# A change to a kernel

A Trainium2 kernel in Tile for eight cores. Each change is traced through the code before it is run; then its result is given, and at the end why.

## The inputs

From the reference program:

~~~python
kernel_name = 'mk_seq_preln_d1_jaxref_r4_29c9e0'
_drawn_inputs = setup_float32
def setup_float32(seed: int=0):
    np.random.seed(seed)
    _w = jnp.asarray
    def _L0_attn_setup():
        import jax, jax.numpy as jnp
        import numpy as np
        NUM_HEADS = 16
        def _l2_normalize_complex(z):
            n = jnp.sqrt(jnp.sum(jnp.abs(z) ** 2, axis=-1, keepdims=True))
            return z / n
        key = jax.random.key(0)
        k1, k2, k3, k4 = jax.random.split(key, 4)
        B, S, D = (4, 1024, 512)
        scale = 1.0 / np.sqrt(D)
        return {'x': jax.random.normal(k1, (B, S, D), dtype=jnp.float32), 'W_q': jax.random.normal(k2, (D, D), dtype=jnp.float32) * scale, 'W_kv': jax.random.normal(k3, (D, D), dtype=jnp.float32) * scale, 'W_o': jax.random.normal(k4, (D, D), dtype=jnp.float32) * scale}
    _L0_attn_in = _L0_attn_setup()
    def _L0_ffn_setup():
        import jax, jax.numpy as jnp
        import numpy as np
        B, S, H, I = (1, 64, 512, 1536)
        def _quantized_matmul(x, w, scale):
            wq = w.astype(jnp.float8_e4m3fn).astype(x.dtype)
            y = jnp.einsum('bsi,io->bso', x, wq)
            return y * scale
        key = jax.random.key(0)
        ks = jax.random.split(key, 7)
        return {'x': jax.random.normal(ks[0], (B, S, H), dtype=jnp.float32), 'gate_w': jax.random.normal(ks[1], (H, I), dtype=jnp.float32) * 0.02, 'up_w': jax.random.normal(ks[2], (H, I), dtype=jnp.float32) * 0.02, 'down_w': jax.random.normal(ks[3], (I, H), dtype=jnp.float32) * 0.02, 'gate_scale': jax.random.uniform(ks[4], (I,), dtype=jnp.float32, minval=0.5, maxval=1.5), 'up_scale': jax.random.uniform(ks[5], (I,), dtype=jnp.float32, minval=0.5, maxval=1.5), 'down_scale': jax.random.uniform(ks[6], (H,), dtype=jnp.float32, minval=0.5, maxval=1.5)}
    _L0_ffn_in = _L0_ffn_setup()
    _d = {'L0_attn_x': _L0_attn_in['x'], 'L0_attn_W_q': _L0_attn_in['W_q'], 'L0_attn_W_kv': _L0_attn_in['W_kv'], 'L0_attn_W_o': _L0_attn_in['W_o'], 'L0_ffn_gate_w': _L0_ffn_in['gate_w'], 'L0_ffn_up_w': _L0_ffn_in['up_w'], 'L0_ffn_down_w': _L0_ffn_in['down_w'], 'L0_ffn_gate_scale': _L0_ffn_in['gate_scale'], 'L0_ffn_up_scale': _L0_ffn_in['up_scale'], 'L0_ffn_down_scale': _L0_ffn_in['down_scale']}
    _x0 = _d['L0_attn_x']
    _d['L0_attn_x'] = jax.random.normal(jax.random.fold_in(jax.random.key(0), 1), (4, 512, 512), dtype=_x0.dtype)
    del _x0
    return _d
def setup_float32(seed=0):
    import zlib
    import numpy as np
    out = dict(_drawn_inputs(seed))
    spreads = {}
    factors = {}
    for name, (base, spread) in spreads.items():
        noise = np.random.default_rng([zlib.crc32(name.encode()), seed]).standard_normal(out[name].shape)
        drawn = base * np.exp(spread * noise) if base else spread * noise
        out[name] = jnp.asarray(drawn.astype(out[name].dtype))
    for name, factor in factors.items():
        out[name] = (out[name] * factor).astype(out[name].dtype)
    return out
def setup_inputs():
    return {k: jnp.asarray(v).astype(jnp.bfloat16) for k, v in setup_float32(0).items()}
~~~

## The kernel

This version passes the check below.

~~~python
import numpy as np
from concourse import mybir
from concourse.libnrt import (
    PhysicalAddress,
    get_dma_mask_from_physical,
    logical_to_physical_core_id,
)
BF = mybir.dt.bfloat16
F32 = mybir.dt.float32
U16 = mybir.dt.uint16
I32 = mybir.dt.int32
ACTF = mybir.ActivationFunctionType
ALU = mybir.AluOpType
AB = ("core_a", "core_b")
ALL = ("core_a", "core_b", "hbm")
def input_shard_spec():
    return {
        "L0_attn_x": (AB, "hbm", None),
        "L0_attn_W_q": (ALL, None),
        "L0_attn_W_o": (ALL, None),
        "L0_ffn_gate_w": ("hbm", AB),
        "L0_ffn_up_w": ("hbm", AB),
        "L0_ffn_down_w": (AB, "hbm"),
        "L0_ffn_down_scale": ("hbm",),
    }
def _bf16(a):
    import ml_dtypes
    return np.ascontiguousarray(a.astype(ml_dtypes.bfloat16))
def _constants():
    n = np.arange(32)
    re = np.zeros((32, 16))
    im = np.zeros((32, 16))
    g_rr = np.zeros((16, 32))
    g_ii = np.zeros((16, 32))
    g_x = np.zeros((16, 32))
    alt = (-1.0) ** n
    re[:, 0] = 1 / np.sqrt(32)
    im[:, 0] = alt / np.sqrt(32)
    g_rr[0] = 1 / 32
    g_ii[0] = alt / 32
    for j in range(1, 16):
        c = np.cos(2 * np.pi * j * n / 32)
        s = np.sin(2 * np.pi * j * n / 32)
        re[:, j] = np.sqrt(2 / 32) * c
        im[:, j] = -np.sqrt(2 / 32) * s
        g_rr[j] = c / 32
        g_ii[j] = -c / 32
        g_x[j] = -s / 32
    fwd = np.zeros((128, 128))
    for h in range(4):
        for r, m in enumerate((re, im)):
            fwd[h * 32 : h * 32 + 32, r * 64 + h * 16 : r * 64 + h * 16 + 16] = m
    inv = np.zeros((128, 3, 128))
    for h in range(4):
        for half in range(2):
            r = slice(half * 64 + h * 16, half * 64 + h * 16 + 16)
            for t, g in enumerate((g_rr, g_ii, g_x)):
                inv[r, t, h * 32 : h * 32 + 32] = g
    ones = np.kron(np.eye(8), np.ones((16, 16)))
    return _bf16(np.concatenate([np.eye(128), fwd, ones, inv.reshape(128, 384)], axis=1))
def _phys(arm, rank):
    lg = arm.logical - arm.logical % 8 + rank
    return logical_to_physical_core_id(lg, arm.node_id_4 & 1, trn_type="TRN2")
def _mask(arm, src, dst):
    return get_dma_mask_from_physical(_phys(arm, src), _phys(arm, dst))
def _send(cc, arm, dst, out_ap, in_ap, sem):
    pa = PhysicalAddress.from_phys(_phys(arm, dst), node_id=arm.node_id_4)
    cc.remote_dma(
        out_ap,
        in_ap,
        remote_sem=sem,
        pid=pa.pnc,
        routing_id=pa.rid,
        dma_engine_mask=_mask(arm, arm.logical % 8, dst),
    )
def kernel(tc, ins, outs):
    nc = tc.nc
    x_d, wq_d, wkv_d, wo_d = (ins["L0_attn_" + k] for k in ("x", "W_q", "W_kv", "W_o"))
    gw_d, uw_d, dw_d = (ins["L0_ffn_" + k] for k in ("gate_w", "up_w", "down_w"))
    gs_d, us_d, ds_d = (ins["L0_ffn_" + k] for k in ("gate_scale", "up_scale", "down_scale"))
    out = outs[0]
    const_d = nc.inline_tensor(_constants(), name="const_tab")
    ET = mybir.EngineType
    with (
        tc.sbuf_pool(name="w", bufs=1) as wp,
        tc.sbuf_pool(name="work", bufs=2) as sp,
        tc.psum_pool(name="pt", bufs=2) as pt,
        tc.psum_pool(name="pa", bufs=4) as pa,
        tc.psum_pool(name="po", bufs=1) as po,
        tc.manual_schedule(engines={ET.PE, ET.Activation, ET.DVE, ET.SP, ET.Pool}),
    ):
        qall, oall = (wp.tile([128, 8, 256], BF, name=n) for n in ("qall", "oall"))
        gall = [wp.tile([128, 8, 256], BF, name=f"gall{j}") for j in range(3)]
        uall = [wp.tile([128, 8, 256], BF, name=f"uall{j}") for j in range(3)]
        dall = wp.tile([128, 8, 768], BF, name="dall")
        carry = wp.tile([128, 4], F32, name="carry")
        yall = [wp.tile([128, 8, w], BF, name=f"yall{i}") for i, w in enumerate((512, 256, 256))]
        x_sb = wp.tile([128, 2, 512], BF, name="x_sb")
        const = wp.tile([128, 768], BF, name="const")
        raw = {k: wp.tile([128, 768], BF, name="raw_" + k) for k in "gud"}
        wraw = {k: wp.tile([64, 512], BF, name="w_" + k) for k in ("q", "o")}
        wkv_sb = wp.tile([128, 4, 512], BF, name="wkv_sb")
        dsc = wp.tile([128, 256], BF, name="dsc")
        scl = wp.tile([24, 128], BF, name="scl")
        ident, fwd, ones = const[:, 0:128], const[:, 128:256], const[:, 256:384]
        inv = const[:, 384:768].rearrange("p (t n) -> p t n", t=3)
        nc.sync.dma_start(out=x_sb[:, 0, :], in_=x_d[0, 0:128, :])
        nc.scalar.dma_start(out=const[:, 0:256], in_=const_d[:, 0:256])
        nc.sync.dma_start(out=x_sb[:, 1, :], in_=x_d[0, 128:256, :])
        nc.gpsimd.dma_start(out=wraw["q"][:], in_=wq_d[:, :])
        nc.scalar.dma_start(out=wkv_sb[:], in_=wkv_d[:, :].rearrange("(c p) d -> p c d", p=128))
        nc.gpsimd.dma_start(out=wraw["o"][:], in_=wo_d[:, :])
        nc.sync.dma_start(out=raw["g"][:].rearrange("p (k i) -> p k i", k=2), in_=gw_d[:, :].rearrange("(k p) i -> p k i", p=128))
        nc.scalar.preload_act_table_set("natural_log_exp_and_others")
        warm = wp.tile([128, 512], BF, name="warm")
        zero = wp.tile([128, 4], F32, name="zero")
        eps = wp.tile([128, 1], F32, name="eps")
        nc.vector.memset(warm[:], 0.0)
        nc.vector.memset(zero[:], 0.0)
        nc.vector.memset(eps[:], 1e-5)
        def warmup(n, pool=po, tag="o1"):
            ps = pool.tile([128, 512], F32, tag=tag, name="warm_ps")
            for k in range(n):
                nc.tensor.matmul(ps[:], lhsT=warm[:, 0:128], rhs=warm[:], start=k == 0, stop=k == n - 1)
        warmup(6)
        cc_cm = tc.collective(
            replica_groups=[list(range(8))],
            shared_outs=[qall[:], oall[:], dall[:], carry[:], *(t[:] for t in (*gall, *uall, *yall))],
            sems=14,
        )
        with cc_cm as cc:
            def gather(dst, src, i):
                inc = cc.remote_dma_broadcast_einops(
                    dst, src, remote_sem=cc.sems[i], repeat="R p f -> S p R f"
                )
                cc.wait_inc(cc.sems[i], inc, acquire=[dst])
            st = wp.tile([128, 2, 6], F32, name="st1")
            mv = wp.tile([128, 2, 2], F32, name="mv1")
            rs = wp.tile([128, 2], F32, name="rs1")
            xn = wp.tile([128, 2, 512], BF, name="xn1")
            xnT = wp.tile([128, 4, 256], BF, name="xnT")
            def stats(i):
                nc.vector.bn_stats(out=st[:, i, :], in_=x_sb[:, i, :])
                nc.vector.bn_aggr(out=mv[:, i, :], in_=st[:, i, :])
                nc.scalar.activation(out=rs[:, i : i + 1], in_=mv[:, i, 1:2], func=ACTF.Ln, bias=eps[:])
                nc.scalar.activation(out=rs[:, i : i + 1], in_=rs[:, i : i + 1], func=ACTF.Exp, scale=-0.5)
            def apply(i):
                nc.vector.tensor_scalar(
                    out=xn[:, i, :], in0=x_sb[:, i, :], scalar1=mv[:, i, 0:1], scalar2=rs[:, i : i + 1],
                    op0=ALU.subtract, op1=ALU.mult,
                )
                ps = pt.tile([128, 4, 128], BF, tag="tp", name="tp")
                for k in range(4):
                    nc.tensor.transpose(ps[:, k, :], xn[:, i, k * 128 : (k + 1) * 128], ident)
                return ps
            wsh = {k: wp.tile([128, 256], BF, name="wsh_" + k) for k in wraw}
            def prep(k, tag, evac):
                if k == "o":
                    ps = po.tile([128, 4, 64], BF, tag=tag, name="ps_wo")
                    for m in range(4):
                        nc.tensor.transpose(ps[:, m, :], wraw[k][:, m * 128 : (m + 1) * 128], ident[0:64, 0:64])
                else:
                    ps = po.tile([128, 4, 64], F32, tag=tag, name="ps_w")
                    for m in range(4):
                        nc.tensor.matmul(
                            ps[:, m, :].rearrange("p (r f) -> p r f", r=2),
                            lhsT=wraw[k][:, m * 128 : (m + 1) * 128],
                            rhs=fwd[0:64, :].rearrange("p (r f) -> p r f", r=2)[:, :, 0:32],
                            start=True,
                            stop=True,
                        )
                evac(out=wsh[k][:], in_=ps[:].rearrange("p a b -> p (a b)"))
            wkvT = wp.tile([128, 4, 512], BF, name="wkvT")
            def prep_kv(m, evac):
                ps = pa.tile([128, 2, 2, 2, 64], F32, tag="acc", name="ps_w")
                for c in range(4):
                    nc.tensor.matmul(
                        ps[:, c // 2, :, c % 2, :],
                        lhsT=wkv_sb[:, c, m * 128 : (m + 1) * 128],
                        rhs=fwd.rearrange("p (r f) -> p r f", r=2),
                        start=True,
                        stop=True,
                    )
                evac(out=wkvT[:, m, :], in_=ps[:].rearrange("p a b c d -> p (a b c d)"))
            stats(0)
            prep("q", "o0", nc.scalar.copy)
            gather(qall[:], wsh["q"][:], 1)
            nc.gpsimd.dma_start(out=const[:, 256:768], in_=const_d[:, 256:768])
            nc.gpsimd.dma_start(out=raw["u"][:].rearrange("p (k i) -> p k i", k=2), in_=uw_d[:, :].rearrange("(k p) i -> p k i", p=128))
            nc.gpsimd.dma_start(out=raw["d"][:].rearrange("p (j n) -> p j n", j=3), in_=dw_d[:, :].rearrange("(j p) n -> p j n", p=128))
            nc.gpsimd.dma_start(out=dsc[:], in_=ds_d[:].unsqueeze(0).to_broadcast([128, 256]))
            nc.gpsimd.dma_start(out=scl[0:12, :], in_=gs_d[:].rearrange("(c p) -> c p", p=128))
            nc.gpsimd.dma_start(out=scl[12:24, :], in_=us_d[:].rearrange("(c p) -> c p", p=128))
            warmup(1)
            nc.vector.bn_stats(out=st[:, 1, :], in_=x_sb[:, 1, :])
            t0 = apply(0)
            nc.vector.bn_aggr(out=mv[:, 1, :], in_=st[:, 1, :])
            nc.scalar.activation(out=rs[:, 1:2], in_=mv[:, 1, 1:2], func=ACTF.Ln, bias=eps[:])
            nc.scalar.activation(out=rs[:, 1:2], in_=rs[:, 1:2], func=ACTF.Exp, scale=-0.5)
            nc.vector.tensor_copy(out=xnT[:, :, 0:128], in_=t0[:])
            prep_kv(0, nc.scalar.copy)
            prep_kv(1, nc.scalar.copy)
            t1 = apply(1)
            prep_kv(2, nc.vector.tensor_copy)
            nc.scalar.copy(out=xnT[:, :, 128:256], in_=t1[:])
            prep_kv(3, nc.vector.tensor_copy)
            prep("o", "o0", nc.scalar.copy)
            gather(oall[:], wsh["o"][:], 2)
            warmup(3)
            qt = {k: [wp.tile([128, 768], BF, name=n + k) for n in ("ex_", "mg_", "t_", "q_")] for k in "gud"}
            def quantize(k, step):
                ex, mg, t, q = qt[k]
                eng = nc.vector if k == "g" else nc.gpsimd
                if step == 0:
                    nc.vector.tensor_scalar(
                        out=ex[:].bitcast(U16), in0=raw[k][:].bitcast(U16), scalar1=0x7F80, scalar2=None, op0=ALU.bitwise_and
                    )
                elif step == 1:
                    nc.vector.tensor_scalar(
                        out=mg[:], in0=ex[:], scalar1=2.0**-6, scalar2=24.0, op0=ALU.max, op1=ALU.mult
                    )
                elif step == 2:
                    eng.tensor_tensor(out=t[:], in0=raw[k][:], in1=mg[:], op=ALU.add)
                elif step == 3:
                    o, a, b = q[:], t[:], mg[:]
                    if k != "d":
                        o = o.rearrange("p (j k i) -> p j k i", j=3, k=2)
                        a, b = (v.rearrange("p (k j i) -> p j k i", j=3, k=2) for v in (a, b))
                    eng.tensor_tensor(out=o, in0=a, in1=b, op=ALU.subtract)
                else:
                    q3 = q[:].rearrange("p (j n) -> p j n", j=3)
                    eng.tensor_tensor(
                        out=q3, in0=q3, in1=dsc[:].unsqueeze(1).to_broadcast([128, 3, 256]), op=ALU.mult
                    )
            def gather_gu(which, j):
                dst, k, sem = (gall, "g", 4) if which == 0 else (uall, "u", 7)
                gather(dst[j][:], qt[k][3][:, j * 256 : (j + 1) * 256], sem + j)
            wqT = wp.tile([128, 2, 8, 128], BF, name="wqT")
            def repack(g):
                nc.vector.tensor_copy(
                    out=wqT[:, g, :, :].rearrange("p a (r f) -> p a r f", r=4),
                    in_=qall[:, 4 * g : 4 * g + 4, :].rearrange("p r (a f) -> p a r f", a=8),
                )
            def project(kind, g):
                ps = pa.tile([128, 2, 256], F32, tag="acc", name="ps")
                for r in range(2):
                    for k in range(4):
                        f0 = g * 256 + r * 128
                        lhsT = wkvT[:, k, f0 : f0 + 128] if kind == "kv" else wqT[:, g, 2 * k + r, :]
                        nc.tensor.matmul(ps[:, r, :], lhsT=lhsT, rhs=xnT[:, k, :], start=k == 0, stop=k == 3)
                sq = sp.tile([128, 2, 256], BF, tag="sq", name="sq")
                nc.scalar.activation(out=sq[:], in_=ps[:], func=ACTF.Square)
                return ps, sq
            def norms(sq):
                pn = pt.tile([128, 256], F32, tag="tp", name="pn")
                for r in range(2):
                    nc.tensor.matmul(pn[:], lhsT=ones, rhs=sq[:, r, :], start=r == 0, stop=r == 1)
                ln = sp.tile([128, 256], F32, tag="ln", name="ln")
                rn = sp.tile([128, 256], F32, tag="rn", name="rn")
                nc.scalar.activation(out=ln[:], in_=pn[:], func=ACTF.Ln)
                nc.scalar.activation(out=rn[:], in_=ln[:], func=ACTF.Exp, scale=-0.5)
                return rn
            tot = wp.tile([128, 4], F32, name="tot")
            kn = [wp.tile([128, 2, 256], BF, name=f"kn{g}") for g in range(2)]
            cs = {(g, i): wp.tile([128, 2, 128], BF, name=f"cs{g}{i}") for g in range(2) for i in range(2)}
            qn = [wp.tile([128, 2, 256], BF, name=f"qn{g}") for g in range(2)]
            def keys(g, kv):
                rn = norms(kv[1])
                for r in range(2):
                    nc.vector.scalar_tensor_tensor(
                        out=kn[g][:, r, :], in0=kv[0][:, r, :], scalar=1.0, in1=rn[:],
                        op0=ALU.mult, op1=ALU.mult, accum_out=tot[:, 2 * g + r : 2 * g + r + 1],
                    )
            def queries(g, qp):
                rn = norms(qp[1])
                nc.vector.tensor_tensor(
                    out=qn[g][:], in0=qp[0][:], in1=rn[:].unsqueeze(1).to_broadcast([128, 2, 256]), op=ALU.mult
                )
            def scan(g, i):
                for r in range(2):
                    n = kn[g][:, r, i * 128 : (i + 1) * 128]
                    nc.vector.tensor_tensor_scan(
                        out=cs[g, i][:, r, :], data0=n, data1=n,
                        initial=cs[g, 0][:, r, 127:128] if i else 0.0, op0=ALU.add, op1=ALU.bypass,
                    )
            for step in range(2):
                for k in "ug":
                    quantize(k, step)
            repack(0)
            repack(1)
            quantize("u", 2)
            quantize("u", 3)
            kv0 = project("kv", 0)
            kv1 = project("kv", 1)
            quantize("g", 2)
            quantize("g", 3)
            gather_gu(0, 0)
            keys(0, kv0)
            q0 = project("q", 0)
            keys(1, kv1)
            q1 = project("q", 1)
            for arm in tc.SwitchCoreId([ET.Pool]):
                r = arm.logical % 8
                if r % 2 == 0:
                    _send(cc, arm, r + 1, carry[:], tot[:], cc.sems[3])
                    _send(cc, arm, r, carry[:], zero[:], cc.sems[3])
                m = _mask(arm, r - r % 2, r)
                cc.wait_inc(cc.sems[3], bin(m).count("1"), acquire=[carry[:]])
            gather_gu(1, 0)
            gather_gu(0, 1)
            scan(0, 0)
            scan(1, 0)
            quantize("d", 0)
            quantize("d", 1)
            quantize("d", 2)
            gather_gu(1, 1)
            quantize("d", 3)
            gather_gu(0, 2)
            quantize("d", 4)
            gather_gu(1, 2)
            gather(dall[:], qt["d"][3][:], 10)
            queries(0, q0)
            queries(1, q1)
            pss = pt.tile([128, 24], BF, tag="tp", name="pss")
            nc.tensor.transpose(pss[:], scl[:], ident[0:24, 0:24])
            scT = wp.tile([128, 24], F32, name="scT")
            nc.scalar.copy(out=scT[:], in_=pss[:])
            warmup(6)
            vT = [wp.tile([128, 2, 2, 128], BF, name=f"vT{i}") for i in range(2)]
            x1 = [wp.tile([128, 512], F32, name=f"x1_{i}") for i in range(2)]
            xn2T = [wp.tile([128, 4, 128], BF, name=f"xn2T{i}") for i in range(2)]
            wos, prods, vps = [None, None], {}, [None, None]
            def products(i, g):
                tk = slice(i * 128, (i + 1) * 128)
                c = cs[g, i]
                if i:
                    scan(g, 1)
                else:
                    for r in range(2):
                        nc.vector.tensor_scalar(
                            out=c[:, r, :], in0=c[:, r, :], scalar1=carry[:, g * 2 + r : g * 2 + r + 1],
                            scalar2=None, op0=ALU.add,
                        )
                pr = sp.tile([128, 2, 2, 128], BF, tag=f"pr{g}", name="pr")
                for a in range(2):
                    nc.vector.tensor_tensor(
                        out=pr[:, a, :, :], in0=c[:], in1=qn[g][:, a, tk].unsqueeze(1).to_broadcast([128, 2, 128]),
                        op=ALU.mult,
                    )
                prods[i, g] = pr
            def inverse(i, g):
                if g == 0:
                    vps[i] = [pa.tile([128, 2, 128], F32, tag="acc", name="ps_v") for _ in range(2)]
                pr = prods[i, g]
                for n, (a, b, t) in enumerate(((0, 0, 0), (1, 1, 1), (0, 1, 2), (1, 0, 2))):
                    for h in range(2):
                        rows = slice(h * 64, h * 64 + 64)
                        nc.tensor.matmul(
                            vps[i][h][:, g, :], lhsT=inv[rows, t, :], rhs=pr[rows, a, b, :], start=n == 0, stop=n == 3
                        )
            def evacuate_values(i, engs):
                for h in range(2):
                    engs[h](out=vT[i][:, h, :, :], in_=vps[i][h][:])
            def project_out(i):
                wos[i] = []
                for half in range(2):
                    w = slice(half * 256, half * 256 + 256)
                    ps = po.tile([128, 256], F32, tag=f"o{half}", name="ps_o")
                    nc.tensor.matmul(ps[:], lhsT=ident, rhs=x_sb[:, i, w], start=True, stop=False)
                    for n, (h, g) in enumerate(((0, 0), (0, 1), (1, 0), (1, 1))):
                        nc.tensor.matmul(
                            ps[:].rearrange("p (r f) -> p r f", r=4),
                            lhsT=vT[i][:, h, g, :],
                            rhs=oall[:].rearrange("p r (m f) -> p r m f", m=4)[:, 4 * half : 4 * half + 4, 2 * g + h, :],
                            start=False,
                            stop=n == 3,
                        )
                    wos[i].append(ps)
            def tiny(name, dt=F32):
                return sp.tile([128, 1], dt, tag=name, name=name)
            def newton_rsqrt(y, var):
                v, nh, sh, t = tiny("v"), tiny("nh"), tiny("sh", I32), tiny("t")
                nc.vector.tensor_scalar(out=v[:], in0=var, scalar1=1e-5, scalar2=None, op0=ALU.add)
                nc.vector.tensor_scalar(
                    out=sh[:], in0=v[:].bitcast(I32), scalar1=1, scalar2=None, op0=ALU.logical_shift_right
                )
                nc.vector.tensor_scalar(out=nh[:], in0=v[:], scalar1=-0.5, scalar2=None, op0=ALU.mult)
                nc.vector.tensor_scalar(
                    out=y.bitcast(I32), in0=sh[:], scalar1=-1.0, scalar2=float(0x5F3759DF), op0=ALU.mult, op1=ALU.add
                )
                for _ in range(3):
                    nc.vector.scalar_tensor_tensor(out=t[:], in0=y, scalar=nh[:], in1=y, op0=ALU.mult, op1=ALU.mult)
                    nc.vector.scalar_tensor_tensor(out=y, in0=t[:], scalar=1.5, in1=y, op0=ALU.add, op1=ALU.mult)
            def stats2(i):
                st, mv = sp.tile([128, 2, 6], F32, tag="st", name="st"), sp.tile([128, 2], F32, tag="mv", name="mv")
                y, nb = tiny("y"), tiny("nb")
                for h in range(2):
                    nc.vector.bn_stats(out=st[:, h, :], in_=wos[i][h][:])
                nc.vector.bn_aggr(out=mv[:], in_=st[:])
                if i == 0:
                    nc.scalar.activation(out=y[:], in_=mv[:, 1:2], func=ACTF.Ln, bias=eps[:])
                    nc.scalar.activation(out=y[:], in_=y[:], func=ACTF.Exp, scale=-0.5)
                else:
                    newton_rsqrt(y[:], mv[:, 1:2])
                nc.vector.scalar_tensor_tensor(
                    out=nb[:], in0=mv[:, 0:1], scalar=-1.0, in1=y[:], op0=ALU.mult, op1=ALU.mult
                )
                return mv, y, nb
            def apply2(i, mv, y, nb):
                xn = sp.tile([128, 512], BF, tag="xn2", name="xn2")
                nc.vector.tensor_scalar(
                    out=xn[:, 0:256], in0=wos[i][0][:], scalar1=mv[:, 0:1], scalar2=y[:], op0=ALU.subtract, op1=ALU.mult
                )
                nc.scalar.activation(out=xn[:, 256:512], in_=wos[i][1][:], func=ACTF.Identity, bias=nb[:], scale=y[:])
                return xn
            def keep_residual(i):
                for h in range(2):
                    nc.scalar.copy(out=x1[i][:, h * 256 : h * 256 + 256], in_=wos[i][h][:])
            def transpose2(i, xn, engs):
                for h in range(2):
                    ps = pt.tile([128, 2, 128], BF, tag="tp", name="tp2")
                    for k in range(2):
                        f0 = (2 * h + k) * 128
                        nc.tensor.transpose(ps[:, k, :], xn[:, f0 : f0 + 128], ident)
                    engs[h](out=xn2T[i][:, 2 * h : 2 * h + 2, :], in_=ps[:])
            fT = [wp.tile([128, 12, 128], BF, name=f"fT{i}") for i in range(2)]
            order = [(ab, j) for j in range(3) for ab in range(4)]
            def gate_up(i, pair):
                ps = pa.tile([128, 2, 2, 128], F32, tag="acc", name="ps_f")
                for q in range(2):
                    ab, j = order[2 * pair + q]
                    for w, wall in enumerate((gall, uall)):
                        for k in range(4):
                            h, kk = divmod(k, 2)
                            nc.tensor.matmul(
                                ps[:, q, w, :],
                                lhsT=wall[j][:, 2 * ab + h, kk * 128 : (kk + 1) * 128],
                                rhs=xn2T[i][:, k, :],
                                start=k == 0,
                                stop=k == 3,
                            )
                return ps
            def activate(i, pair, ps):
                for q in range(2):
                    ab, j = order[2 * pair + q]
                    c = 3 * ab + j
                    sg = sp.tile([128, 128], BF, tag=f"sg{q}", name="sg")
                    nc.scalar.activation(out=sg[:], in_=ps[:, q, 0, :], func=ACTF.Silu, scale=scT[:, c : c + 1])
                    nc.vector.scalar_tensor_tensor(
                        out=fT[i][:, 2 * pair + q, :], in0=ps[:, q, 1, :], scalar=scT[:, 12 + c : 13 + c], in1=sg[:],
                        op0=ALU.mult, op1=ALU.mult,
                    )
            def ffn_in(i, pair):
                activate(i, pair, gate_up(i, pair))
            def down(i, tag, half=None):
                ps = (pa if tag == "acc" else po).tile([128, 512], F32, tag=tag, name="ps_d")
                for n in range(12):
                    ab, j = order[n]
                    if half is None:
                        o, rhs = ps[:].rearrange("p (h n) -> p h n", h=2), dall[:, 2 * ab : 2 * ab + 2, j * 256 : (j + 1) * 256]
                    else:
                        o, rhs = ps[:, 0:256], dall[:, 2 * ab + half, j * 256 : (j + 1) * 256]
                    nc.tensor.matmul(o, lhsT=fT[i][:, n, :], rhs=rhs, start=n == 0, stop=n == 11)
                return ps
            def finish(ps, i, n, c0, width):
                w = slice(c0, c0 + width)
                mine = yall[n][:, 0, :]
                nc.vector.tensor_tensor(out=mine, in0=ps[:, :width], in1=x1[i][:, w], op=ALU.add)
                sem = cc.sems[11 + n]
                for arm in tc.SwitchCoreId([ET.Pool, ET.SP]):
                    r = arm.logical % 8
                    if r:
                        _send(cc, arm, 0, yall[n][:, r, :], mine, sem)
                    else:
                        inc = sum(bin(_mask(arm, k, 0)).count("1") for k in range(1, 8))
                        cc.wait_inc(sem, inc, acquire=[yall[n][:]])
                        nc.sync.dma_start(
                            out=out[:, :, :].rearrange("b (h i p) f -> p (b h) i f", h=2, i=2)[:, :, i, w],
                            in_=yall[n][:],
                        )
            products(0, 0)
            inverse(0, 0)
            products(0, 1)
            inverse(0, 1)
            evacuate_values(0, (nc.scalar.copy, nc.scalar.copy))
            products(1, 0)
            project_out(0)
            inverse(1, 0)
            warmup(2, pt, "tp")
            ln0 = stats2(0)
            products(1, 1)
            inverse(1, 1)
            warmup(3, pt, "tp")
            xn0 = apply2(0, *ln0)
            transpose2(0, xn0, (nc.vector.tensor_copy, nc.vector.tensor_copy))
            nc.scalar.preload_act_table_set("silu_and_others")
            evacuate_values(1, (nc.scalar.copy, nc.scalar.copy))
            ffn_in(0, 0)
            keep_residual(0)
            ffn_in(0, 1)
            project_out(1)
            p2 = gate_up(0, 2)
            ln1 = stats2(1)
            activate(0, 2, p2)
            xn1 = apply2(1, *ln1)
            keep_residual(1)
            for p in range(3, 6):
                ffn_in(0, p)
            transpose2(1, xn1, (nc.scalar.copy, nc.scalar.copy))
            ffn_in(1, 0)
            d0 = down(0, "acc")
            ffn_in(1, 1)
            finish(d0, 0, 0, 0, 512)
            for p in range(2, 6):
                ffn_in(1, p)
            finish(down(1, "o0", 0), 1, 1, 0, 256)
            finish(down(1, "o1", 1), 1, 2, 256, 256)
~~~

## The check

Each version is built for the chip and then run in the instruction-level simulator with its race detector on. The run must end, and the outputs must be finite and agree with the reference within bounds. A version can fail by a data race, a semaphore race, a deadlock, NaN or inf, wrong values, a read of memory that it has not written, or a refusal by the build. The simulator fills memory that was never written with NaN and refuses most reads of bytes that still belong to an earlier tile. Tile gives a tile its slot at its first write; tiles of one tag take their slots in the order in which the code first writes them, while other ready work may be reordered; a deadlock over slots is found when the kernel is built.

## Change 1, to the kernel above

~~~diff
--- before.py
+++ after.py
@@ -22,6 +22,7 @@
         "L0_ffn_up_w": ("hbm", AB),
         "L0_ffn_down_w": (AB, "hbm"),
         "L0_ffn_down_scale": ("hbm",),
+        "L0_ffn_up_scale": (AB,),
     }
 def _bf16(a):
     import ml_dtypes
@@ -101,7 +102,9 @@
         wraw = {k: wp.tile([64, 512], BF, name="w_" + k) for k in ("q", "o")}
         wkv_sb = wp.tile([128, 4, 512], BF, name="wkv_sb")
         dsc = wp.tile([128, 256], BF, name="dsc")
-        scl = wp.tile([24, 128], BF, name="scl")
+        scl = wp.tile([12, 128], BF, name="scl")
+        ush = wp.tile([128, 3], F32, name="ush")
+        ush_raw = wp.tile([128, 3], BF, name="ush_raw")
         ident, fwd, ones = const[:, 0:128], const[:, 128:256], const[:, 256:384]
         inv = const[:, 384:768].rearrange("p (t n) -> p t n", t=3)
         nc.sync.dma_start(out=x_sb[:, 0, :], in_=x_d[0, 0:128, :])
@@ -149,6 +152,8 @@
                     out=xn[:, i, :], in0=x_sb[:, i, :], scalar1=mv[:, i, 0:1], scalar2=rs[:, i : i + 1],
                     op0=ALU.subtract, op1=ALU.mult,
                 )
+                return turn(i)
+            def turn(i):
                 ps = pt.tile([128, 4, 128], BF, tag="tp", name="tp")
                 for k in range(4):
                     nc.tensor.transpose(ps[:, k, :], xn[:, i, k * 128 : (k + 1) * 128], ident)
@@ -189,8 +194,8 @@
             nc.gpsimd.dma_start(out=raw["u"][:].rearrange("p (k i) -> p k i", k=2), in_=uw_d[:, :].rearrange("(k p) i -> p k i", p=128))
             nc.gpsimd.dma_start(out=raw["d"][:].rearrange("p (j n) -> p j n", j=3), in_=dw_d[:, :].rearrange("(j p) n -> p j n", p=128))
             nc.gpsimd.dma_start(out=dsc[:], in_=ds_d[:].unsqueeze(0).to_broadcast([128, 256]))
-            nc.gpsimd.dma_start(out=scl[0:12, :], in_=gs_d[:].rearrange("(c p) -> c p", p=128))
-            nc.gpsimd.dma_start(out=scl[12:24, :], in_=us_d[:].rearrange("(c p) -> c p", p=128))
+            nc.gpsimd.dma_start(out=scl[:], in_=gs_d[:].rearrange("(c p) -> c p", p=128))
+            nc.gpsimd.dma_start(out=ush_raw[:], in_=us_d[:].rearrange("(j p) -> p j", p=128))
             warmup(1)
             nc.vector.bn_stats(out=st[:, 1, :], in_=x_sb[:, 1, :])
             t0 = apply(0)
@@ -200,14 +205,25 @@
             nc.vector.tensor_copy(out=xnT[:, :, 0:128], in_=t0[:])
             prep_kv(0, nc.scalar.copy)
             prep_kv(1, nc.scalar.copy)
-            t1 = apply(1)
+            nc.vector.tensor_scalar(
+                out=xn[:, 1, :], in0=x_sb[:, 1, :], scalar1=mv[:, 1, 0:1], scalar2=rs[:, 1:2],
+                op0=ALU.subtract, op1=ALU.mult,
+            )
             prep_kv(2, nc.vector.tensor_copy)
+            prep_kv(3, nc.vector.tensor_copy)
+            t1 = turn(1)
             nc.scalar.copy(out=xnT[:, :, 128:256], in_=t1[:])
-            prep_kv(3, nc.vector.tensor_copy)
             prep("o", "o0", nc.scalar.copy)
             gather(oall[:], wsh["o"][:], 2)
             warmup(3)
             qt = {k: [wp.tile([128, 768], BF, name=n + k) for n in ("ex_", "mg_", "t_", "q_")] for k in "gud"}
+            dus = wp.tile([128, 768], BF, name="dus")
+            def down_scales():
+                nc.vector.tensor_copy(out=ush[:], in_=ush_raw[:])
+                for j in range(3):
+                    nc.vector.tensor_scalar(
+                        out=dus[:, j * 256 : (j + 1) * 256], in0=dsc[:], scalar1=ush[:, j : j + 1], scalar2=None, op0=ALU.mult
+                    )
             def quantize(k, step):
                 ex, mg, t, q = qt[k]
                 eng = nc.vector if k == "g" else nc.gpsimd
@@ -228,10 +244,7 @@
                         a, b = (v.rearrange("p (k j i) -> p j k i", j=3, k=2) for v in (a, b))
                     eng.tensor_tensor(out=o, in0=a, in1=b, op=ALU.subtract)
                 else:
-                    q3 = q[:].rearrange("p (j n) -> p j n", j=3)
-                    eng.tensor_tensor(
-                        out=q3, in0=q3, in1=dsc[:].unsqueeze(1).to_broadcast([128, 3, 256]), op=ALU.mult
-                    )
+                    eng.tensor_tensor(out=q[:], in0=q[:], in1=dus[:], op=ALU.mult)
             def gather_gu(which, j):
                 dst, k, sem = (gall, "g", 4) if which == 0 else (uall, "u", 7)
                 gather(dst[j][:], qt[k][3][:, j * 256 : (j + 1) * 256], sem + j)
@@ -283,20 +296,23 @@
                         out=cs[g, i][:, r, :], data0=n, data1=n,
                         initial=cs[g, 0][:, r, 127:128] if i else 0.0, op0=ALU.add, op1=ALU.bypass,
                     )
-            for step in range(2):
-                for k in "ug":
-                    quantize(k, step)
+            quantize("g", 0)
+            quantize("g", 1)
             repack(0)
             repack(1)
-            quantize("u", 2)
-            quantize("u", 3)
             kv0 = project("kv", 0)
             kv1 = project("kv", 1)
+            quantize("u", 0)
+            quantize("u", 1)
+            quantize("u", 2)
             quantize("g", 2)
+            quantize("u", 3)
             quantize("g", 3)
             gather_gu(0, 0)
             keys(0, kv0)
             q0 = project("q", 0)
+            quantize("d", 0)
+            quantize("d", 1)
             keys(1, kv1)
             q1 = project("q", 1)
             for arm in tc.SwitchCoreId([ET.Pool]):
@@ -309,9 +325,7 @@
             gather_gu(1, 0)
             gather_gu(0, 1)
             scan(0, 0)
-            scan(1, 0)
-            quantize("d", 0)
-            quantize("d", 1)
+            down_scales()
             quantize("d", 2)
             gather_gu(1, 1)
             quantize("d", 3)
@@ -320,12 +334,13 @@
             gather_gu(1, 2)
             gather(dall[:], qt["d"][3][:], 10)
             queries(0, q0)
+            scan(1, 0)
             queries(1, q1)
-            pss = pt.tile([128, 24], BF, tag="tp", name="pss")
-            nc.tensor.transpose(pss[:], scl[:], ident[0:24, 0:24])
-            scT = wp.tile([128, 24], F32, name="scT")
+            pss = pt.tile([128, 12], BF, tag="tp", name="pss")
+            nc.tensor.transpose(pss[:], scl[:], ident[0:12, 0:12])
+            scT = wp.tile([128, 12], F32, name="scT")
             nc.scalar.copy(out=scT[:], in_=pss[:])
-            warmup(6)
+            warmup(9)
             vT = [wp.tile([128, 2, 2, 128], BF, name=f"vT{i}") for i in range(2)]
             x1 = [wp.tile([128, 512], F32, name=f"x1_{i}") for i in range(2)]
             xn2T = [wp.tile([128, 4, 128], BF, name=f"xn2T{i}") for i in range(2)]
@@ -350,7 +365,7 @@
                 prods[i, g] = pr
             def inverse(i, g):
                 if g == 0:
-                    vps[i] = [pa.tile([128, 2, 128], F32, tag="acc", name="ps_v") for _ in range(2)]
+                    vps[i] = [pt.tile([128, 2, 128], F32, tag="tp", name="ps_v") for _ in range(2)]
                 pr = prods[i, g]
                 for n, (a, b, t) in enumerate(((0, 0, 0), (1, 1, 1), (0, 1, 2), (1, 0, 2))):
                     for h in range(2):
@@ -426,34 +441,35 @@
             fT = [wp.tile([128, 12, 128], BF, name=f"fT{i}") for i in range(2)]
             order = [(ab, j) for j in range(3) for ab in range(4)]
             def gate_up(i, pair):
-                ps = pa.tile([128, 2, 2, 128], F32, tag="acc", name="ps_f")
-                for q in range(2):
-                    ab, j = order[2 * pair + q]
-                    for w, wall in enumerate((gall, uall)):
+                banks = []
+                for wall in (gall, uall):
+                    ps = pa.tile([128, 4, 128], F32, tag="acc", name="ps_f")
+                    banks.append(ps)
+                    for q in range(2):
+                        ab, j = order[2 * pair + q]
                         for k in range(4):
                             h, kk = divmod(k, 2)
                             nc.tensor.matmul(
-                                ps[:, q, w, :],
+                                ps[:, q, :],
                                 lhsT=wall[j][:, 2 * ab + h, kk * 128 : (kk + 1) * 128],
                                 rhs=xn2T[i][:, k, :],
                                 start=k == 0,
                                 stop=k == 3,
                             )
-                return ps
-            def activate(i, pair, ps):
+                return banks
+            def activate(i, pair, banks):
+                sg = sp.tile([128, 2, 128], BF, tag="sg", name="sg", bufs=3)
                 for q in range(2):
                     ab, j = order[2 * pair + q]
                     c = 3 * ab + j
-                    sg = sp.tile([128, 128], BF, tag=f"sg{q}", name="sg")
-                    nc.scalar.activation(out=sg[:], in_=ps[:, q, 0, :], func=ACTF.Silu, scale=scT[:, c : c + 1])
-                    nc.vector.scalar_tensor_tensor(
-                        out=fT[i][:, 2 * pair + q, :], in0=ps[:, q, 1, :], scalar=scT[:, 12 + c : 13 + c], in1=sg[:],
-                        op0=ALU.mult, op1=ALU.mult,
-                    )
+                    nc.scalar.activation(out=sg[:, q, :], in_=banks[0][:, q, :], func=ACTF.Silu, scale=scT[:, c : c + 1])
+                nc.vector.tensor_tensor(
+                    out=fT[i][:, 2 * pair : 2 * pair + 2, :], in0=banks[1][:, 0:2, :], in1=sg[:], op=ALU.mult
+                )
             def ffn_in(i, pair):
                 activate(i, pair, gate_up(i, pair))
             def down(i, tag, half=None):
-                ps = (pa if tag == "acc" else po).tile([128, 512], F32, tag=tag, name="ps_d")
+                ps = (pt if tag == "tp" else po).tile([128, 512], F32, tag=tag, name="ps_d")
                 for n in range(12):
                     ab, j = order[n]
                     if half is None:
@@ -482,33 +498,36 @@
             inverse(0, 0)
             products(0, 1)
             inverse(0, 1)
+            warmup(2)
             evacuate_values(0, (nc.scalar.copy, nc.scalar.copy))
             products(1, 0)
             project_out(0)
-            inverse(1, 0)
-            warmup(2, pt, "tp")
+            warmup(3, pa, "acc")
             ln0 = stats2(0)
-            products(1, 1)
-            inverse(1, 1)
-            warmup(3, pt, "tp")
             xn0 = apply2(0, *ln0)
             transpose2(0, xn0, (nc.vector.tensor_copy, nc.vector.tensor_copy))
             nc.scalar.preload_act_table_set("silu_and_others")
-            evacuate_values(1, (nc.scalar.copy, nc.scalar.copy))
-            ffn_in(0, 0)
+            p0 = gate_up(0, 0)
+            products(1, 1)
+            activate(0, 0, p0)
             keep_residual(0)
             ffn_in(0, 1)
+            inverse(1, 0)
+            inverse(1, 1)
+            evacuate_values(1, (nc.scalar.copy, nc.vector.tensor_copy))
+            ffn_in(0, 2)
             project_out(1)
-            p2 = gate_up(0, 2)
+            p3 = gate_up(0, 3)
             ln1 = stats2(1)
-            activate(0, 2, p2)
+            activate(0, 3, p3)
+            p4 = gate_up(0, 4)
             xn1 = apply2(1, *ln1)
+            activate(0, 4, p4)
             keep_residual(1)
-            for p in range(3, 6):
-                ffn_in(0, p)
-            transpose2(1, xn1, (nc.scalar.copy, nc.scalar.copy))
+            ffn_in(0, 5)
+            transpose2(1, xn1, (nc.scalar.copy, nc.vector.tensor_copy))
             ffn_in(1, 0)
-            d0 = down(0, "acc")
+            d0 = down(0, "tp")
             ffn_in(1, 1)
             finish(d0, 0, 0, 0, 512)
             for p in range(2, 6):
~~~

### Trace

1. Hunks in diff order.
 - `input_shard_spec`: up_scale sharded over `AB`.
 - `scl` shrinks to [12,128]; `ush` F32 [128,3] and `ush_raw` BF [128,3] are new.
 - `apply` is split, with `turn` doing the transposes (tag tp).
 - DMAs: `scl[:]` from gate scales; `ush_raw` from up scales.
 - `apply(1)` is unrolled; `turn(1)` moves after `prep_kv(3)`. `dus` and `down_scales` are new.
 - `quantize` step 4 multiplies by `dus`.
 - Quantize steps, `scan(1, 0)` and `down_scales()` are reordered.
 - `pss`, `scT` become 12 wide; warmup(9).
 - `vps` goes from acc to tp.
 - `gate_up` uses two acc banks; `activate` uses one `sg` [128,2,128] with bufs=3; `down` takes tp in place of acc.
 - The tail is reordered.

2. Do the up scales match the rows they multiply? Gate scales are unsharded: 1536 = 12·128. `down_w` is split on rows by `AB`, and `"(j p) n -> p j n", j=3` makes 384 local rows, so `AB` means four parts. `us_d` under the same `AB` has 384 entries, and `"(j p) -> p j"` yields [128,3]: entry (p,j) is local row 128j+p. `raw["d"]` places row 128j+p at partition p, columns 256j to 256j+255. `dus[:, j * 256 : (j + 1) * 256]` uses `ush[:, j : j + 1]`: j=0 columns 0–255, j=1 256–511, j=2 512–767. The scales line up.

3. Is the algebra preserved? The old product was silu(g·gs)·(u·us) times w·ds; the new one is silu(g·gs)·u times w·ds·us. `scT[:, 12 + c : 13 + c]` is gone from `activate`, so the scale is applied once. The extra rounding is `dus` to bf16, a relative 2^-8 at most per weight; this is of the size of roundings already present in `q_d` and `fT`.

4. Who writes `ush`, `dus`, `dsc` before their reads? `ush_raw` and `dsc` come from Pool DMAs in the load block. `down_scales()` copies `ush` and fills all 768 columns of `dus` on VectorE, in the code before `quantize("d", 4)`, which is after `quantize("d", 3)`. Tile tracks the RAW across engines. The scalar pointer is F32. The DMA has a 256-byte stride in its last dimension, so 384 descriptors of 2 bytes; the Trainium skill's DMA page calls such a last dimension one descriptor per element, slow but lowered. 384 descriptors is a small count. Whether the builder wants a flag for it cannot be seen in the print.

5. Transpose of 12 rows: input `scl[:]` [12,128], identity `ident[0:12, 0:12]`, output [128,12] BF. Twelve is even and the step is one, so each 2-byte pair fills one aligned PSUM word. `scT` is [128,12] and c = 3·ab+j runs 0 to 11, so every read is inside.

6. Front reorder. `xn[:, 1, :]` is written from `mv[:,1]` and `rs[:,1]`, both earlier in code. `turn(1)` then reads it; `t1` is the second tp tile, `t0` having been copied already. The four `prep_kv` tiles take four acc slots and each has its evacuation in the same call. `turn` is defined before the first `apply` call. Nothing open here.

7. Quantize order. For u: 0,1,2,3; g: 0,1 then 2,3; d: 0,1 before `keys(1, kv1)`, 2 after `down_scales`, then 3, 4. Each step follows its predecessor. Could VectorE now wait on another core in a circle? `repack` waits for `qall`, whose sends were issued on every core long before; `keys(1)` feeds `tot` and the carry send, and d steps 0 and 1 wait only for a load. The list of semaphore operations keeps its order 1, 2, 4, 3, 7, 5, 8, 6, 9, 10, then 11–13, so no increment or wait changes hands.

8. Scans. `scan(1, 0)` now follows `queries(0, q0)` but precedes `products(0, 1)`, which adds the carry to `cs[1, 0]`. `products(1, 1)` calls `scan(1, 1)` with `cs[1, 0][:, r, 127:128]` after that add. `products(1, 0)` likewise follows `products(0, 0)`. The carried prefix is included as before.

9. tp slots (2), in code order. `pn` tiles are each consumed by Ln; `pss` is consumed by the copy. `vps[0]`: two tiles, both read by `evacuate_values(0)`. `project_out(0)` uses o0/o1. `transpose2(0)`: two tiles, each copied in its loop trip. `vps[1]`: two tiles, first written in `inverse(1, 0)`; `evacuate_values(1)` reads both, and no tp tile is first written in between. `transpose2(1)`: two, copied. `d0`: one, read by `finish(d0, ...)`; no other tp tile follows. A first write never needs a slot whose last reader stands later in code, so no cycle appears.

10. acc slots (4). kv0, kv1, q0, q1 fill four, the kv tiles being read by `keys`. `warmup(3, pa, "acc")` takes one with no reader. Pair (0,0): two banks, activated before (0,1) takes two. Pair 2: two, activated. p3: two, then `activate(0, 3, p3)` precedes p4. Pairs 5 and (1,0)–(1,5) repeat two at a time. The maximum is four even with a neighbouring pair unreleased.

11. o0/o1. The warmup(2) tile on o1 precedes `project_out(0)`; `keep_residual(0)` is the last reader and precedes `project_out(1)`; `keep_residual(1)` precedes the last two `down` calls. `x1[i]` is written before `finish`. These close.

12. Row tiles. `inverse` uses rows 0–63 and 64–127, into `vps[i][0]` and `vps[i][1]`, two separate bank-padded tiles, so different row tiles do not share a bank. Groups g=0 and g=1 in one bank run one after the other; a start clears bits, not the finished g=0 data. `pr` tags have two buffers, for (0,g) and (1,g), so a delayed `inverse(1, 0)` still finds its data.

13. `gate_up` banks: [128,4,128] F32 is 2048 bytes, one bank. Slices 2 and 3 stay unwritten: are they read? `banks[0][:, q, :]` with q 0, 1 and `banks[1][:, 0:2, :]` read only written columns. The q=0 group stops at k=3 before q=1 starts, so clearing is harmless. The `tensor_tensor` has one PSUM input and one SBUF input, which VectorE allows. `fT[i][:, 2 * pair : 2 * pair + 2, :]` covers indices 0–11 over six pairs, matching `order[n]` in `down`.

14. `sg` with bufs=3 costs 1536 bytes against 1024 before; `dus` adds 1536. The growth is about 2 KiB. The per-tile `bufs` keyword is not used elsewhere in the print, so its acceptance rests on the builder.

15. Activation sets. Ln and Exp in `stats2(0)` precede the silu preload; `stats2(1)` takes `newton_rsqrt`; afterwards only Copy, Identity and Silu run on ScalarE.

16. Weighing: no fault follows from the printed lines. The riskiest new access is `vps` sharing two tp slots with transposes and `d0`; it is closed by `evacuate_values(1, ...)` standing before `transpose2(1, ...)`. What remains is the acceptance of `bufs=3` and of the strided scale DMA. The forecast is a pass.

Verdict before the run: it passes the check (chance of passing: 85 in 100).

### Result

The version passed the check.

## Why change 1 passed

A near version read memory that it had not written, or went out of bounds:

~~~text
concourse.bass_interp.WorkerFailure: Worker process crashed during simulation: 1 (exit code 1), 2 (exit code 1), 3 (exit code 1), 4 (exit code 1), 5 (exit code 1), 6 (exit code 1), 7 (exit code 1), 8 (exit code 1)
Worker 1 raised RuntimeError: Attempt to read data for sbuf tensor dus_254 (id: 54) accessed memory that's uninitialized
(The other workers' errors are in this exception's `raised`, and on stderr.)
~~~

From that version to this one:

~~~diff
--- before.py
+++ after.py
@@ -220,8 +220,8 @@
             dus = wp.tile([128, 768], BF, name="dus")
             def down_scales():
-                nc.scalar.copy(out=ush[:], in_=ush_raw[:])
+                nc.vector.tensor_copy(out=ush[:], in_=ush_raw[:])
                 for j in range(3):
-                    nc.scalar.activation(
-                        out=dus[:, j * 256 : (j + 1) * 256], in_=dsc[:], func=ACTF.Copy, scale=ush[:, j : j + 1]
+                    nc.vector.tensor_scalar(
+                        out=dus[:, j * 256 : (j + 1) * 256], in0=dsc[:], scalar1=ush[:, j : j + 1], scalar2=None, op0=ALU.mult
                     )
             def quantize(k, step):
@@ -326,4 +326,5 @@
             gather_gu(0, 1)
             scan(0, 0)
+            down_scales()
             quantize("d", 2)
             gather_gu(1, 1)
@@ -334,5 +335,4 @@
             gather(dall[:], qt["d"][3][:], 10)
             queries(0, q0)
-            down_scales()
             scan(1, 0)
             queries(1, q1)
~~~

The new tile `dus` could most easily have broken. Its one reader is step 4, `eng.tensor_tensor(out=q[:], in0=q[:], in1=dus[:], op=ALU.mult)`. Its one writer is `down_scales()`.

Defining that function writes nothing; the call's place does. Tile derives a read-after-write dependency from accesses in traced order, so a writer placed after the reader gives the reader nothing to wait for.

In this version `down_scales()` follows `scan(0, 0)` and precedes `quantize("d", 2)`, hence also `quantize("d", 4)`. Three trips fill columns 0–255, 256–511 and 512–767. The VectorE writes therefore order the Pool read.

In the near version the call stood after `queries(0, q0)`, behind `quantize("d", 4)` and the `dall` gather. Its message, "sbuf tensor dus_254 ... accessed memory that's uninitialized", names the tile. It does not name the instruction, which is very likely the step 4 multiply, since no other line reads `dus`.

The move from ScalarE to VectorE does not cure this by itself: either engine's write would come too late at the old place. That mix was not run.

The deciding rule is write before read in traced order. It comes from the code and the message.

The trace in hindsight. Step 4 decided it: it asked who writes `dus` before its reads, and found all 768 columns filled "in the code before `quantize("d", 4)`". That is the order the near version lacked.

Recounts agree: 384 local up scales, a 2048-byte bank, `sg` from 1024 to 1536 bytes, at most four acc tiles.

Step 16 ranked the `vps` slots as the riskiest access, while the near run failed at `dus`, which step 4 had already closed.

Step 14 left acceptance of `bufs=3` to the builder, and step 4 left the strided scale load open. The pass settles both for the build and simulator; a chip was not run.

To carry over. When a change adds a precomputed tile filled by a helper function, compare the place of the helper's call, not its definition, with the first instruction that reads the tile.
